# A change to a kernel

A Trainium2 kernel in raw Bass. Each change is traced through the code before it is run; then its result is given, and at the end why.

## The inputs

From the reference program:

~~~python
kernel_name = 'mk_xattn_ffn_d1_seqx_r4_b9a22c'
~~~

The reference program's inputs, by name, type and shape:

~~~text
x: float32 [4, 512, 512]
ctx_1024: float32 [4, 512, 256]
L0_xattn_Wq: float32 [512, 512]
L0_xattn_bq: float32 [512]
L0_xattn_Wk: float32 [256, 512]
L0_xattn_bk: float32 [512]
L0_xattn_Wv: float32 [256, 512]
L0_xattn_bv: float32 [512]
L0_xattn_Wkv_dca: float32 [256, 1024]
L0_xattn_bkv_dca: float32 [1024]
L0_xattn_qn_w: float32 [32]
L0_xattn_qn_b: float32 [32]
L0_xattn_kn_w: float32 [32]
L0_xattn_kn_b: float32 [32]
L0_xattn_kn_dca_w: float32 [32]
L0_xattn_kn_dca_b: float32 [32]
L0_xattn_Wo: float32 [512, 512]
L0_xattn_bo: float32 [512]
L0_ffn_lut: float32 [16]
L0_ffn_gate_idx: int32 [1376, 512]
L0_ffn_up_idx: int32 [1376, 512]
L0_ffn_down_idx: int32 [512, 1376]
~~~

## The kernel

This version passes the check below. Parts that the changes do not touch are left out, as marked.

~~~python
from contextlib import ExitStack
import concourse.bass as bass
from concourse import mybir
# ... lines 4 to 10 stand in the diff
P = 128
B, S, D = 4, 512, 512
KD = 256
H, HD = 16, 32
DCA = 16
INTER = 1376
NLUT = 16
T = S // P
KQ, KC = D // P, KD // P
G = H * HD // P
HG = P // HD
HALF = H // 2
NU = 2 * T
NS = T * H // 2
NR = 2 * G * T
# ... lines 26 to 40 stand in the diff
PRODUCTS = ([("gate_up", i) for i in range(0, 5)] + [("down", 0, 0), ("down", 0, 2)]
            + [("gate_up", i) for i in range(5, 9)] + [("down", 1, 0), ("down", 1, 2)]
            + [("gate_up", i) for i in range(9, IT)] + [("down", 2, 0), ("down", 2, 2)])
FFN_SLOT = dict(zip([1, 3, 5, 7, 9] + [S_ONE + m for m in (2, 5, 8, 11, 14, 17, 20, 22, 25, 27)] + [S_SHIFT, S_SHIFT + 1], PRODUCTS))
# ... lines 45 to 51 stand in the diff
TURN_AT = {4: 0, 5: 1, 10: 2, 11: 3}
def nth(batch, per, k):
    base, ahead = batch
    return base * per + (ahead * per + k)
def xattn_ffn(nc, A, out):
    nc.disable_value_cache = True
    ctx = ExitStack()
    with ctx:
        def sb(name, shape, dt):
            return ctx.enter_context(nc.sbuf_tensor(name, shape, dt))
        wf_hi = sb("wf_hi", [P, WCOLS], F16)
        wf_lo = sb("wf_lo", [P, WCOLS], F16)
        wq = [sb(f"wq{i}", [P, KQ, D], F16) for i in range(2)]
        wk = [sb(f"wk{i}", [P, KC, D], F16) for i in range(2)]
        wv = [sb(f"wv{i}", [P, KC, D], F16) for i in range(2)]
        wd = [sb(f"wd{i}", [P, KC, 2 * D], F16) for i in range(2)]
        wo = [sb(f"wo{i}", [P, G, D], F16) for i in range(2)]
        b16 = {n: sb("b16_" + n, [P, D], F16) for n in ("q", "k", "d", "o")}
# ... lines 70 to 83 stand in the diff
        xvar = sb("xvar", [P, 2, 2], F32)
        xrstd = sb("xrstd", [P, 2, 2], F32)
        hvar = sb("hvar", [P, 2, H], F32)
        hrstd = sb("hrstd", [P, 2, H], F32)
        nmax = sb("nmax", [P, 2, T, H], F32)
# ... lines 89 to 96 stand in the diff
            a = at[0]
            at[0] += n
            assert at[0] <= words, at[0]
            return arena[:, a:a + n]
        def tiles16(n):
            return [cut(n * S // 2).bitcast(F16).rearrange("p (k s) -> p k s", k=n) for _ in range(2)]
        xs = [cut(D) for _ in range(2)]
        blk = [cut(H * 96 // 2).bitcast(F16).rearrange("p (h c) -> p h c", h=H) for _ in range(2)]
# ... lines 105 to 112 left out
        a_end = at[0]
        sd = arena[:, a_p:a_p + T * H * DCA].rearrange("p (r k) -> p r k", k=DCA)
        at[0] = a_p
        cT = tiles16(KC)
        c0 = {n: [cut(KC * P // 2).bitcast(F16).rearrange("p (k s) -> p k s", k=KC) for _ in range(2)] for n in "md"}
        at[0] = a_end - KQ * S
        xT2 = tiles16(KQ)
        assert at[0] == a_end
        kT = cut(H * S // 2).bitcast(F16).rearrange("p (h s) -> p h s", h=H)
        xT = tiles16(KQ)
        a_x = at[0]
        x2 = cut(T * D).rearrange("p (t n) -> p t n", t=T)
        a_h = at[0]
# ... lines 126 to 132 stand in the diff
        st_kv = [cut(KC * D) for _ in range(2)]
        st_o = cut(G * D)
        at[0] = a_stage + 6144
        st_d = cut(KC * 2 * D)
        assert at[0] <= a_end - KQ * S
        pat = [blk[i].rearrange("p h c -> p (h c)")[:, 0:HALF * HD].rearrange("p (h c) -> p h c", h=HALF) for i in range(2)]
# ... lines 139 to 166 stand in the diff
            def row(name, lo, hi):
                return A[name][lo:hi].rearrange("(o n) -> o n", o=1)
            def load_x(batch, t, src):
                sp.dma_start(xs[t % 2], src).then_inc(s[f"x_in{t % 2}"], 16)
            flat = A["x"].rearrange("b s n -> (b s n)")
# ... lines 172 to 189 stand in the diff
                sp.dma_start(lnw[key][DCA:P, :], row(name, 0, HD).to_broadcast([P - DCA, HD])).then_inc(s["small_in"], 16)
            for key, name in (("kw0", "kn_dca_w"), ("kb0", "kn_dca_b")):
                sp.dma_start(lnw[key][0:DCA, :], row(name, 0, HD).to_broadcast([DCA, HD])).then_inc(s["small_in"], 16)
            sp.dma_start(st_d.rearrange("p (k n) -> p k n", k=KC),
# ... lines 194 to 221 stand in the diff
                    sp.wait_ge(s["out_stored"], sp.snap(b * (16 * T)))
                sp.dma_start(x2, A["x"][bass.ds(b, 1)].rearrange("a (t p) n -> p (a t) n", p=P)).then_inc(s["res_in"], 16)
            def store(b, static):
                val = (lambda v: v) if static else sp.snap
                for t in range(T):
                    dst = tile_of(flat_out, val(xaddr(b, 0, t)))
                    sp.wait_ge(s["down_evac"], val(b * (3 * T) + (2 * T + t + 1)))
                    sp.dma_start(dst, x2[:, t, :]).then_inc(s["out_stored"], 16)
            def batch(b, first):
                val = (lambda v: v) if first else sp.snap
                src = [tile_of(flat, val(xaddr(b, 1, t))) for t in range(T)]
                if not first:
                    sp.wait_ge(s["hsum_set"], val(b * NU + NU))
# ... lines 235 to 251 left out
        def _(pool):
# ... lines 253 to 257 left out
            def link(ins):
                n[0] += 1
                ins.then_inc(s["pool_chain"], 1)
                pool.wait_ge(s["pool_chain"], n[0])
            pool.memset(mhalf[:, :], -0.5).then_inc(s["ident_set"], 1)
            link(pool.memset(ident[:, :], 0.0))
            pool.affine_select(out=ident[:, :], in_=ident[:, :], compare_op=ALU.not_equal, fill=1.0, base=0,
                               pattern=[[-1, P]], channel_multiplier=1).then_inc(s["ident_set"], 1)
            link(pool.memset(ident_h[:, :], 0.0))
            pool.affine_select(out=ident_h[:, :], in_=ident_h[:, :], compare_op=ALU.not_equal, fill=1.0, base=0,
                               pattern=[[-1, P]], channel_multiplier=1).then_inc(s["ident_set"], 1)
            pool.memset(ones[:, :], 1.0 / 64)
            link(pool.memset(ones_m[:, :], 1.0 / 64))
            link(pool.memset(ones_d[:, :], 0.0))
            pool.memset(ones_m[:, 0:DCA], 0.0)
            pool.memset(ones_d[:, 0:DCA], 1.0 / 64).then_inc(s["ident_set"], 1)
            link(pool.memset(pat[0], 0.0))
            link(pool.memset(pat[1], 0.0))
            for j in range(HALF):
                for i in range(2):
# ... lines 278 to 299 stand in the diff
                    m = rows(it)
                    pool.wait_ge(s["h_set"], nth(f, IT, it + 1))
                    take_wait()
                    pool.tensor_scalar(hT[0][0:m, it % RING, :], sg[it % 2][0:m, :], 1.0, 0.0, ALU.mult, ALU.add)\
                        .then_inc(s["h_hi"], 1)
            def norm(kind, t, bt):
                i = t % 2
                pool.wait_ge(s[f"var{kind}"], nth(bt, T, t + 1))
                pool.tensor_tensor(xrstd[:, kind - 1, i:i + 1], xvar[:, kind - 1, i:i + 1], mhalf[:, 0:1],
                                   ALU.pow).then_inc(s[f"rstd{kind}"], 1)
            def bias(b_):
                if b_ in "kd":
                    pool.wait_ge(s["b_cent"], "kd".index(b_) + 1)
# ... lines 313 to 316 left out
                pool.tensor_tensor(b16[b_][64:P, :], st_b[b_][64:P, :], b16[b_][64:P, :], ALU.subtract).then_inc(s["bias_set"], 1)
                pool.wait_ge(s["bias_set"], "qkdo".index(b_) + 1)
            def split_context(bt):
                pool.wait_ge(s["cT_lo"], nth(bt, 1, 1))
                take_wait()
                for i in range(2):
                    pool.memset(c0["m"][i], 0.0)
                    last = pool.memset(c0["d"][i], 0.0)
# ... lines 325 to 327 left out
                for i in range(2):
                    pool.tensor_scalar(c0["m"][i][:, :, DCA:P], cT[i][:, :, DCA:P], 1.0, 0.0, ALU.mult, ALU.add)
                    last = pool.tensor_scalar(c0["d"][i][:, :, 0:DCA], cT[i][:, :, 0:DCA], 1.0, 0.0, ALU.mult, ALU.add)
# ... lines 331 to 334 left out
            def core(a, before, between, nxt, prev):
                def rstd(u):
                    pool.wait_ge(s["hvar_set"], nth(a, NU, u + 1))
                    pool.tensor_tensor(hrstd[:, u % 2, :], hvar[:, u % 2, :], mhalf[:, :], ALU.pow).then_inc(s["hrstd_set"], 1)
                def scale(u):
                    w, bb = ((lnw["qw"], lnw["qb"]) if u < T else (lnw["kw0"], lnw["kb0"]) if u == T
                             else (lnw["kw"], lnw["kb"]))
                    v3 = heads(qn[u % 2])
                    pool.wait_ge(s["qc_set"], nth(a, NU, u + 1))
                    pool.tensor_tensor(v3, v3, w[:, :].unsqueeze(1).to_broadcast([P, H, HD]), ALU.mult).then_inc(s["mul_set"], 1)
                    pool.wait_ge(s["mul_set"], nth(a, NU, u + 1))
                    pool.tensor_tensor(v3, v3, bb[:, :].unsqueeze(1).to_broadcast([P, H, HD]), ALU.add).then_inc(s["qn_set"], 1)
                rstd(0)
                if prev is not None:
                    tail(prev)
                else:
                    for b_ in "kdo":
                        bias(b_)
                for u in range(NU + 2):
                    before(u)
                    if u + 1 < NU:
                        rstd(u + 1)
                    if u < NU:
                        scale(u)
                    if u == 0:
                        split_context(a)
                    between(u)
                for slot in range(S_ONE, S_TWO):
                    before(slot)
                    between(slot)
                for n_ in range(G * T):
                    if nxt is not None and n_ in NORM_AT:
# ... lines 367 to 378 stand in the diff
            core((B - 1, 0), nothing, ffn_of((B - 2, 0)), None, (B - 2, 0))
            tail((B - 1, 0))
            for piece in FFN:
# ... lines 382 to 408 stand in the diff
                    m = rows(it)
                    act.wait_ge(s["gate_done"], nth(f, IT, it + 1))
                    if it >= 2:
                        act.wait_ge(s["h_lo"], nth(f, IT, it - 1))
                    act.activation(sg[it % 2][0:m, :], ps[0:m, FB, :], ACT.Tanh, scale=0.5 / WS).then_inc(s["tanh_set"], 1)
            def turn(kind, t, bt):
                act.wait_ge(s[f"ps{kind}"], nth(bt, T, t + 1))
                bank = LB[kind - 1][t]
                act.activation((xT if kind == 1 else xT2)[0][:, :, t * P:(t + 1) * P],
                               ps[:, bank, :].rearrange("p (k s) -> p k s", k=KQ), ACT.Copy).then_inc(s[f"hi{kind}"], 1)
            def context_hi(bt):
                act.wait_ge(s["ctx_in"], nth(bt, 16, 16))
                act.activation(cT[0].rearrange("p k s -> p (k s)"), ctx_raw, ACT.Copy).then_inc(s["cT_hi"], 1)
# ... lines 422 to 429 left out
            def core(a, between, nxt, prev):
# ... lines 431 to 433 left out
                def block_hi(u):
# ... lines 435 to 437 left out
                    src = heads(qn[u % 2])
# ... lines 439 to 442 left out
                def block_out(u):
                    act.wait_ge(s["blk_ps"], nth(a, 2 * NU, 2 * u + 1))
                    dst = qT if u < T else kT
# ... lines 446 to 464 left out
                for m in range(NS):
                    t, p = divmod(m, H // 2)
                    act.wait_ge(s["max_set"], nth(a, NS, m + 1))
                    for j in range(2):
                        h = 2 * p + j
                        sc = ps[:, SC + 2 * (m % 3) + j, DCA:S]
                        last = act.activation(sc, sc, ACT.Exp, bias=nmax[:, 0, t, h:h + 1], accum_out=den[:, 0, t, h:h + 1])
# ... lines 472 to 483 left out
                for half in range(2):
                    last = act.activation(qT[96:P, half * HALF, :], ps16(AB)[96:P, half * S:(half + 1) * S], ACT.Copy)
# ... lines 486 to 510 left out
            act.wait_ge(s["w_cent"], 2)
            act.activation(fl(wk[0]), st_kv[0], ACT.Copy, scale=WS)
            act.activation(fl(wv[0]), st_kv[1], ACT.Copy, scale=WS).then_inc(s["w_hi"], 1)
            square((0, 0), 0)
            square((0, 0), 1)
            act.wait_ge(s["w_cent"], 3)
            act.activation(fl(wd[0]), st_d, ACT.Copy, scale=WS).then_inc(s["w_hi"], 1)
            act.wait_ge(s["wo_in"], 16)
            act.activation(fl(wo[0]), st_o, ACT.Copy, scale=WS).then_inc(s["w_hi"], 1)
            act.wait_ge(s["pat_ps"], 2)
            for t in range(T):
                for half in range(2):
# ... lines 523 to 531 stand in the diff
            core((B - 1, 0), ffn_of((B - 2, 0)), None, (B - 2, 0))
            tail((B - 1, 0))
            for piece in FFN:
                ffn((B - 1, 0), piece)
        @block.vector
        def _(dve):
            n = [0]
            def take_wait():
                dve.memset(idle[:, 0:1], 0.0)
            def link(ins):
                n[0] += 1
                ins.then_inc(s["dve_chain"], 1)
                dve.wait_ge(s["dve_chain"], n[0])
            def centre(v):
                r = v.shape[1]
# ... lines 547 to 583 stand in the diff
                dve.tensor_tensor(hT[1][0:m, it % RING, :], sg[it % 2][0:m, :], hT[0][0:m, it % RING, :], ALU.subtract)\
                   .then_inc(s["h_lo"], 1)
            def ffn(f, piece):
                if piece[0] == "gate_up":
                    it = piece[1]
                    m = rows(it)
                    g = sg[it % 2][0:m, :]
                    dve.wait_ge(s["tanh_set"], nth(f, IT, it + 1))
                    dve.scalar_tensor_tensor(out=g, in0=g, scalar=1.0, in1=ps[0:m, FB, :], op0=ALU.add, op1=ALU.mult)\
                       .then_inc(s["gate_used"], 1)
                    dve.wait_ge(s["gate_used"], nth(f, IT, it + 1))
                    dve.wait_ge(s["up_done"], nth(f, IT, it + 1))
# ... lines 596 to 599 left out
                else:
                    _, grp, t0 = piece
# ... lines 602 to 607 left out
            def norm(kind, t, bt):
                i, kk = t % 2, kind - 1
                src, dst = (xs[i], xs[i]) if kind == 1 else (x2[:, t, :], ln2[t])
                if kind == 1:
                    dve.wait_ge(s[f"x_in{i}"], nth(bt, 8 * T, 16 * (t // 2 + 1)))
                else:
                    dve.wait_ge(s["x2_set"], nth(bt, T, t + 1))
                if t >= 2:
                    dve.wait_ge(s[f"xn{kind}"], nth(bt, T, t - 1))
                dve.bn_stats(stat[:, kk, i, :], src).then_inc(s[f"stat{kind}"], 1)
                dve.wait_ge(s[f"stat{kind}"], nth(bt, T, t + 1))
                take_wait()
                dve.bn_aggr(mv[:, kk, i, :], stat[:, kk, i, :]).then_inc(s[f"mean{kind}"], 1)
                dve.wait_ge(s[f"mean{kind}"], nth(bt, T, t + 1))
                dve.tensor_scalar(xvar[:, kk, i:i + 1], mv[:, kk, i, 1:2], EPS_X, None, ALU.add).then_inc(s[f"var{kind}"], 1)
                dve.wait_ge(s[f"rstd{kind}"], nth(bt, T, t + 1))
                dve.tensor_scalar(dst, src, mv[:, kk, i, 0:1], xrstd[:, kk, i:i + 1], ALU.subtract, ALU.mult)\
                   .then_inc(s[f"xn{kind}"], 1)
            def turn(kind, t, bt):
                dve.wait_ge(s[f"hi{kind}"], nth(bt, T, t + 1))
                cols = slice(t * P, (t + 1) * P)
# ... lines 629 to 663 left out
            def core(a, between, nxt, prev):
                def block_lo(u):
                    dve.wait_ge(s["blk_hi"], nth(a, NU, u + 1))
                    o = blk[u % 2]
                    c_0 = 2 * HD if u < T else HD
                    dve.tensor_tensor(o[:, :, c_0:c_0 + HD], heads(qn[u % 2]), o[:, :, 0:HD], ALU.subtract).then_inc(s["blk_set"], 1)
                def block_out(u):
                    dve.wait_ge(s["blk_ps"], nth(a, 2 * NU, 2 * u + 2))
                    dst = qT if u < T else kT
# ... lines 673 to 712 left out
                for w in range(2):
                    last = dve.tensor_copy(caug[:, :, :, w, 0], shift[:, w, :, :])
                last.then_inc(s["c_hi"], 1)
                dve.wait_ge(s["c_hi"], nth(a, 1, 1))
                for w in range(2):
                    last = dve.tensor_tensor(caug[:, :, :, w, 1], shift[:, w, :, :], caug[:, :, :, w, 0], ALU.subtract)
# ... lines 719 to 734 left out
                            turn(1, TURN_AT[n_], nxt)
                    between(S_TWO + n_)
                attn_lo(G - 1)
            fl = lambda a: a[:, :, :].rearrange("p k n -> p (k n)")
            def low(dst, src, hi):
                return dve.scalar_tensor_tensor(out=dst, in0=src, scalar=WS, in1=hi, op0=ALU.mult, op1=ALU.subtract)
            def bias(b_):
                link(dve.tensor_scalar(st_b[b_], st_b[b_], WS, None, ALU.mult))
                link(dve.tensor_scalar(b16[b_][:, :], st_b[b_], 1.0, None, ALU.mult))
                dve.tensor_tensor(b16[b_][64:P, :], st_b[b_][64:P, :], b16[b_][64:P, :], ALU.subtract).then_inc(s["bias_set"], 1)
            dve.wait_ge(s["pat_set"], 1)
            norm(1, 0, (0, 0))
            norm(1, 1, (0, 0))
            dve.wait_ge(s["wq_in"], 16)
            centre(heads(st_q)).then_inc(s["w_cent"], 1)
            n_small = 4 + 2 + 4 + 2 + 2
            dve.wait_ge(s["small_in"], 16 * n_small)
            dve.wait_ge(s["w_cent"], 1)
            link(centre(heads(st_b["q"])))
            bias("q")
            turn(1, 0, (0, 0))
            turn(1, 1, (0, 0))
            dve.wait_ge(s["w_hi"], 1)
            low(fl(wq[1]), st_q, fl(wq[0])).then_inc(s["w_lo"], 1)
# ... lines 759 to 762 left out
            dve.wait_ge(s["wkv_in"], 32)
            centre(heads(st_kv[0])).then_inc(s["w_cent"], 1)
            dve.wait_ge(s["wd_in"], 16)
            dk = st_d.rearrange("p (k n) -> p k n", k=KC)
            dve.wait_ge(s["w_cent"], 2)
            link(centre(heads(dk[:, 0, 0:D])))
            centre(heads(dk[:, 1, 0:D])).then_inc(s["w_cent"], 1)
            dve.wait_ge(s["w_cent"], 3)
            for b_ in "kd":
                last = centre(heads(st_b[b_]))
                last.then_inc(s["b_cent"], 1)
# ... lines 774 to 784 stand in the diff
            low(fl(wv[1]), st_kv[1], fl(wv[0])).then_inc(s["w_lo"], 1)
            normalise((0, 0), 0)
            dve.wait_ge(s["w_hi"], 3)
            low(fl(wd[1]), st_d, fl(wd[0])).then_inc(s["w_lo"], 1)
# ... lines 789 to 796 stand in the diff
            core((B - 1, 0), ffn_of((B - 2, 0)), None, (B - 2, 0))
            tail((B - 1, 0))
            tail_end((B - 1, 0))
            for piece in FFN:
                ffn((B - 1, 0), piece)
        @block.tensor
        def _(pe):
            pe.wait_ge(s["pat_set"], 1)
            pe.wait_ge(s["ident_set"], 4)
            for i in range(2):
                for j in range(HALF):
                    last = pe.transpose(ps16(TB + i)[96:P, j * P:(j + 1) * P], pat[i][:, j, :], ident_h[:, :])
                last.then_inc(s["pat_ps"], 1)
            def product(dst, terms, wait=None):
# ... lines 811 to 816 left out
                for i, (l, r) in enumerate(todo):
                    last = pe.matmul(dst, l, r, start=(i == 0), stop=(i == len(todo) - 1))
                return last
            both = lambda f: [f(0), f(1)]
            def ffn(f, piece):
                wf = (wf_hi, wf_lo)
                if piece[0] == "gate_up":
                    it = piece[1]
                    m = rows(it)
                    if it == 0:
# ... lines 827 to 837 stand in the diff
                    lo, hi = DOWN[grp]
                    if t0 == 0:
                        pe.wait_ge(s["h_lo"], nth(f, IT, hi))
                        pe.wait_ge(s["h_set"], nth(f, IT, (5, 9, IT)[grp]))
                    for t in (t0, t0 + 1):
                        if t >= 2 and grp < 2:
# ... lines 844 to 851 stand in the diff
                pe.wait_ge(s[f"xn{kind}"], nth(bt, T, t + 1))
                if t >= 2 and kind == 1:
                    pe.wait_ge(s["lo1"], nth(bt, T, t - 1))
                for k in range(KQ):
                    last = pe.transpose(ps[:, bank, k * P:(k + 1) * P], src[:, k * P:(k + 1) * P], ident[:, :])
                last.then_inc(s[f"ps{kind}"], 1)
            def tail(b):
                pe.wait_ge(s["aT_lo"], nth(b, G, G))
# ... lines 860 to 868 left out
            def core(a, between, nxt, prev):
                def project(u):
                    t = u % T
                    cols = slice(t * P, (t + 1) * P)
# ... lines 873 to 898 left out
                def transpose_blocks(u):
                    pe.wait_ge(s["blk_set"], nth(a, NU, u + 1))
                    for half in range(2):
                        if u:
                            pe.wait_ge(s["blk_act" if half == 0 else "blk_dve"], nth(a, NU, u))
                        for j in range(HALF):
                            last = pe.transpose(ps16(TB + half)[0:96, j * P:(j + 1) * P], blk[u % 2][:, half * HALF + j, :], ident_h[:, :])
# ... lines 906 to 921 left out
                for m in range(NS):
# ... lines 923 to 925 left out
                    for j in range(2):
                        h = 2 * p + j
                        last = pe.matmul(ps[:, SC + 2 * (m % 3) + j, :], qT[0:96, h, t * P:(t + 1) * P], kT[0:96, h, :], start=True, stop=True)
# ... lines 929 to 934 left out
                for half in range(2):
                    for t in range(T):
                        last = pe.transpose(ps16(AB)[96:P, half * S + t * P:half * S + (t + 1) * P],
# ... lines 938 to 941 left out
                def scores_t(n_):
# ... lines 943 to 945 left out
                    for p in range(2):
# ... lines 947 to 949 left out
                        for j in range(2):
                            h = g * HG + 2 * p + j
                            last = pe.matmul(ps[:, SC + 2 * (r % 2) + j, :], kT[:, h, kt * P:(kt + 1) * P], qT[:, h, :], start=True, stop=True)
                        last.then_inc(s["ST_done"], 1)
                def weigh_values(n_):
                    g, kt = divmod(n_, T)
                    pe.wait_ge(s["probs_set"], nth(a, NR, 2 * n_ + 2))
                    if kt == 0 and g >= 2:
                        pe.wait_ge(s["aT_lo"], nth(a, G, g - 1))
                    for j in range(HG):
                        h = g * HG + j
                        last = pe.matmul(ps[j * HD:(j + 1) * HD, AB + g % 2, :], v_sb[:, kt, h * HD:(h + 1) * HD], probs[n_ % 2][:, j, :],
                                         start=(kt == 0), stop=(kt == T - 1), tile_position=(0, j * HD))
                    last.then_inc(s["pv_done"], 1)
                for n_ in range(G * T + 1):
                    if n_ < G * T:
                        scores_t(n_)
# ... lines 967 to 972 stand in the diff
            for t in range(T):
# ... lines 974 to 981 stand in the diff
            core((B - 1, 0), ffn_of((B - 2, 0)), None, (B - 2, 0))
            tail((B - 1, 0))
            tail_end((B - 1, 0))
            for piece in FFN:
                ffn((B - 1, 0), piece)
def kernel(**inputs):
    import numpy as np
# ... lines 989 to 991 left out
    src = {k.replace("L0_xattn_", "").replace("L0_ffn_", ""): np.asarray(v) for k, v in inputs.items()}
# ... lines 993 to 1002 left out
    bias = np.concatenate([src["bk"], src["bv"]]).reshape(H, 2, HD)
# ... lines 1004 to 1010 left out
    down = np.pad(src["down_idx"].T, ((0, IT * P - INTER), (0, 0))).reshape(IT, P, D).transpose(1, 0, 2).reshape(P, IT * D)
# ... lines 1012 to 1016 left out
~~~

## The check

Each version is built for the chip and then run in the instruction-level simulator with its race detector on. The run must end, and the outputs must be finite and agree with the reference within bounds. A version can fail by a data race, a semaphore race, a deadlock, NaN or inf, wrong values, a read of memory that it has not written, or a refusal by the build. The simulator fills memory that was never written with NaN and refuses most reads of bytes that still belong to an earlier tile. The race detector takes semaphore waits and drains, with what follows from them, as order. Queue order serves between TensorE's matmuls and transposes, except in the row-tile case below; on another engine it does not order a compute instruction's write after an earlier compute instruction's read, whatever the distance. It also counts as data races, when nothing orders them, two engines on one PSUM bank and 32-partition quadrant, reads included; two matmuls from different row tiles of one tiling mode into one bank and quadrant; and two Pool instructions in which different Q7 cores both read or both write the same 16 partitions, the cores being counted from each operand's start partition. A wait on an engine's compute instruction covers its earlier compute instructions. Most reads of SBUF or PSUM bytes last written under another tensor's name are refused, padding included.

## Change 1, to the kernel above

~~~diff
--- before.py
+++ after.py
@@ -4,7 +4,6 @@
 F32 = mybir.dt.float32
 F16 = mybir.dt.float16
 I32 = mybir.dt.int32
-U16 = mybir.dt.uint16
 ALU = mybir.AluOpType
 ACT = mybir.ActivationFunctionType
 AX_X = mybir.AxisListType.X
@@ -26,15 +25,23 @@
 IT = -(-INTER // P)
 LAST = INTER - (IT - 1) * P
 WCOLS = 2 * KQ * INTER + IT * D
-UP0, DN0 = KQ * INTER, 2 * KQ * INTER
-NCH = 40
-CH = WCOLS // NCH
+NCH = 3 * IT
+NJ, NR4 = 4, 4
+STAGES, EARLY = 4, 4
 QK_SCALE = float(HD) ** -0.5
 WS = 256.0
 EPS_X, EPS_H = 1e-5, 1e-6
 RING = 5
 DOWN = ((0, 4), (4, 8), (8, IT))
-assert NCH * CH == WCOLS and T == 4
+assert NJ * NR4 == NLUT and T == 4
+def block_at(it):
+    return WCOLS if it == IT else it * (2 * KQ * P + D)
+def gate_up_at(which, i, it):
+    return block_at(it) + (which * KQ + i) * (P if it < IT - 1 else LAST)
+def down_at(it):
+    return block_at(it + 1) - D
+CHUNKS = [span for it_ in range(IT) for span in (
+    (block_at(it_), gate_up_at(1, 0, it_)), (gate_up_at(1, 0, it_), down_at(it_)), (down_at(it_), block_at(it_ + 1)))]
 S_ONE = NU + 2
 S_SHIFT = S_ONE + NS
 S_TWO = S_SHIFT + 2
@@ -45,7 +52,8 @@
 FFN_SLOT.update({slot + 1: ("low", p[1]) for slot, p in list(FFN_SLOT.items()) if p[0] == "gate_up"})
 FFN = [FFN_SLOT[slot] for slot in sorted(FFN_SLOT)]
 LOOKUP_SLOT = {slot: c for c, slot in enumerate(
-    list(range(S_ONE)) + [S_ONE + i * NS // 20 for i in range(20)] + [S_SHIFT, S_SHIFT + 1] + [S_TWO + 2 * i for i in range(8)])}
+    list(range(S_ONE)) + [S_ONE + 3 * i + 1 for i in range(10)] + [S_SHIFT]
+    + [S_TWO + n_ for n_ in (0, 1, 2, 3, 6, 7, 8, 9, 12, 13, 14, 15)])}
 assert len(FFN) == len(PRODUCTS) + IT and len(LOOKUP_SLOT) == NCH
 AUG = ((0, 1, HG), (0, HG, HALF), (HALF, HALF + 1, H))
 NORM_AT = {2: 0, 3: 1, 8: 2, 9: 3}
@@ -70,14 +78,11 @@
         ones = sb("ones", [P, P], F16)
         ones_m = sb("ones_m", [P, P], F16)
         ones_d = sb("ones_d", [P, P], F16)
-        bvm, bvd, bvs = (sb(n, [P, G], F32) for n in ("bvm", "bvd", "bvs"))
+        bvs = sb("bvs", [P, G], F32)
         lnw = {n: sb("ln_" + n, [P, HD], F32) for n in ("qw", "qb", "kw", "kb", "kw0", "kb0")}
         ident = sb("ident", [P, P], F32)
         ident_h = sb("ident_h", [P, P], F16)
-        lut = sb("lut", [P, NLUT], F32)
-        lut_d = sb("lut_d", [P, NLUT // 2], F32)
         mhalf = sb("mhalf", [P, H], F32)
-        cmean = sb("cmean", [P, 64], F32)
         idle = sb("idle", [P, 5], F32)
         stat = sb("stat", [P, 2, 2, 6], F32)
         mv = sb("mv", [P, 2, 2, 2], F32)
@@ -89,8 +94,7 @@
         den = sb("den", [P, 2, T, H], F32)
         shift = sb("shift", [P, 2, T, H], F32)
         caug = sb("caug", [P, T, H, 2, 2], F16)
-        l_spare = sb("l_spare", [P, CH], F32)
-        words = 50 * 512
+        words = 51 * 512
         arena = sb("arena", [P, words], F32)
         at = [0]
         def cut(n):
@@ -126,7 +130,7 @@
         hT = tiles16(RING)
         ln2 = [arena[:, a_h + i * D:a_h + (i + 1) * D] for i in range(T)]
         sg = [cut(D) for _ in range(2)]
-        assert at[0] == words
+        assert at[0] == words - 512
         aT = [[qT[:, HG * g + i, :] for g in range(G)] for i in range(2)]
         at[0] = a_stage
         st_q = cut(KQ * D)
@@ -139,28 +143,42 @@
         at[0] = a_x
         st_b = {n: cut(D) for n in "qkdo"}
         at[0] = a_x
-        l_leaf = [cut(CH) for _ in range(8)]
-        l_w = [l_leaf[0], cut(CH), l_spare[:, :]]
-        l_idx = [cut(CH).bitcast(I32) for _ in range(2)]
-        l_b0 = [cut(CH // 2).bitcast(U16) for _ in range(2)]
-        l_m = [cut(CH // 2).bitcast(U16) for _ in range(3)]
+        wide = lambda: cut(NR4 * 256).bitcast(F16)
+        oh_late = [wide() for _ in range(2)]
+        l_rep = [wide() for _ in range(2)]
+        l_oh = [wide() for _ in range(2)] + oh_late
+        assert at[0] == words
+        at[0] = a_end - KQ * S
+        cmean = cut(64)
+        bvm, bvd = cut(G), cut(G)
+        STEP = block_at(1)
+        l_idx = [wf_lo[:, i * 2 * STEP:(i + 1) * 2 * STEP].bitcast(I32) for i in range(STAGES)]
+        c_at = WCOLS - D
+        l_c = [wf_lo[:, c_at + i * P:c_at + (i + 1) * P].rearrange("p (q k) -> p q k", q=NJ) for i in range(2)]
+        l_small = wf_lo[:, c_at + 2 * P:WCOLS].bitcast(F32)
+        eye4, eye4b = l_small[:, 0:32], l_small[:, 32:64]
+        lut_w, lut_l, l_j = (l_small[:, 64 + 4 * i:68 + 4 * i] for i in range(3))
+        lut_h = l_small[:, 76:78].bitcast(F16)
+        assert STAGES * 2 * STEP <= c_at
         ps = ctx.enter_context(nc.psum_tensor("ps", [P, 8, 512], F32))
         SC, VB, TB, AB, FB = 0, 0, 2, 4, 6
         LB = ((FB, FB + 1, FB, FB + 1), (TB, TB + 1, FB, FB + 1))
         ps16 = lambda bank: ps[:, bank, :].bitcast(F16)
-        names = """wq_in wkv_in wd_in wo_in small_in lut_in idx_in0 idx_in1
+        names = """wq_in wkv_in wd_in wo_in small_in lut_in idx_in0 idx_in1 idx_in2 idx_in3
+            idx_16 rep_in0 rep_in1
             ident_set pat_set pat_ps pat_copied pool_chain dve_chain w_hi w_cent b_cent w_lo bias_set lut_ready
-            b0_set mask_set leaf_act leaf_pool pair_a pair_b tree_a tree_b l_selected l_hi l_lo
+            oh_set oh_used l_out
             x_in0 x_in1 ctx_in res_in out_stored cT_hi cT_lo c0_zero c0_set
             stat1 mean1 var1 rstd1 xn1 ps1 hi1 lo1 stat2 mean2 var2 rstd2 xn2 ps2 hi2 lo2
             proj_done v_done v_evac sq_set hsum_set hvar_set hrstd_set qc_set mul_set qn_set blk_hi blk_set blk_ps blk_act blk_dve
             S_done max_set S_exp dca_max sd_set ed_set den_set ln_set shift_set c_hi c_set aug_ps aug_act aug_dve
             ST_done probs_set pv_done aT_hi aT_lo wo_done x2_set
-            gate_done up_done tanh_set gate_used h_set h_hi h_lo down_done down_evac""".split()
+            gate_done up_done tanh_set gate_used h_set h_hi h_lo down_done down_evac""".split() + [f"idx_out{it}" for it in range(IT)]
         s = {n: ctx.enter_context(nc.semaphore(n)) for n in names}
         heads = lambda a: a.rearrange("p (h d) -> p h d", d=HD)
         rows = lambda it: P if it < IT - 1 else LAST
         down_bank = lambda grp, t: TB + t % 2 if grp == 2 and t >= 2 else FB + t % 2
+        idx16 = nc.dram_tensor("idx16", (P, WCOLS), F16, kind="Internal").ap()
         block = ctx.enter_context(nc.Block())
         @block.sync
         def _(sp):
@@ -172,18 +190,46 @@
             flat_out = out.rearrange("b s n -> (b s n)")
             tile_of = lambda a, first: a[bass.ds(first, P * D)].rearrange("(p n) -> p n", n=D)
             xaddr = lambda base, ahead, t: base * (S * D) + (ahead * (S * D) + t * (P * D))
+            def load_idx(it):
+                if it >= STAGES:
+                    sp.wait_ge(s["idx_16"], it - STAGES + 1)
+                m = rows(it)
+                gate_up = A["idx"][:, 0:2 * KQ * INTER].rearrange("p (i n) -> p i n", i=2 * KQ)[:, :, it * P:it * P + m]
+                down = A["idx"][:, 2 * KQ * INTER + it * D:2 * KQ * INTER + (it + 1) * D]
+                dst = l_idx[it % STAGES]
+                sp.dma_start(dst[:, 0:2 * KQ * m].rearrange("p (i n) -> p i n", i=2 * KQ), gate_up).then_inc(s[f"idx_in{it % STAGES}"], 16)
+                sp.dma_start(dst[:, 2 * KQ * m:2 * KQ * m + D], down).then_inc(s[f"idx_in{it % STAGES}"], 16)
+            def store_idx(it):
+                cols = slice(block_at(it), block_at(it + 1))
+                sp.wait_ge(s["idx_16"], it + 1)
+                sp.dma_start(idx16[:, cols], wf_hi[:, cols]).then_inc(s[f"idx_out{it}"], 16)
+                if it + STAGES < IT:
+                    load_idx(it + STAGES)
+            def load_rep(c):
+                lo, hi = CHUNKS[c]
+                if c % 3 == 0:
+                    sp.wait_ge(s[f"idx_out{c // 3}"], 16)
+                if c >= 2:
+                    sp.wait_ge(s["oh_set"], NJ * (c - 1))
+                src = idx16[:, lo:hi].rearrange("(g k) n -> k g n", g=NR4)
+                for r in range(NR4):
+                    dst = l_rep[c % 2][r * 32:(r + 1) * 32, 0:NR4 * (hi - lo)].rearrange("p (g n) -> p g n", g=NR4)
+                    sp.dma_start(dst, src).then_inc(s[f"rep_in{c % 2}"], 16)
             for t in range(2):
                 load_x((0, 0), t, tile_of(flat, xaddr(0, 0, t)))
             sp.dma_start(st_q.rearrange("p (k n) -> p k n", k=KQ),
                          A["Wq"].rearrange("(k p) n -> p k n", p=P)).then_inc(s["wq_in"], 16)
+            load_idx(0)
             for i, n in enumerate(("Wk", "Wv")):
                 sp.dma_start(st_kv[i].rearrange("p (k n) -> p k n", k=KC),
                              A[n].rearrange("(k p) n -> p k n", p=P)).then_inc(s["wkv_in"], 16)
-            sp.dma_start(lut[:, :], row("lut", 0, NLUT).to_broadcast([P, NLUT])).then_inc(s["lut_in"], 16)
+            lut_of = A["lut"].rearrange("(q r) -> r q", r=NR4)
+            for r in range(NR4):
+                sp.dma_start(lut_w[r * 32:(r + 1) * 32, :], lut_of[r:r + 1, :].to_broadcast([32, NJ])).then_inc(s["lut_in"], 16)
             for n, src in (("q", row("bq", 0, D)), ("k", row("bk", 0, D)), ("d", row("bkv_dca", 0, D)), ("o", row("bo", 0, D))):
                 sp.dma_start(st_b[n], src.to_broadcast([P, D])).then_inc(s["small_in"], 16)
-            sp.dma_start(bvm[:, :], A["bv"]).then_inc(s["small_in"], 16)
-            sp.dma_start(bvd[:, :], A["bvd"]).then_inc(s["small_in"], 16)
+            sp.dma_start(bvm, A["bv"]).then_inc(s["small_in"], 16)
+            sp.dma_start(bvd, A["bvd"]).then_inc(s["small_in"], 16)
             for key, name in (("qw", "qn_w"), ("qb", "qn_b"), ("kw", "kn_w"), ("kb", "kn_b")):
                 sp.dma_start(lnw[key][:, :], row(name, 0, HD).to_broadcast([P, HD])).then_inc(s["small_in"], 16)
             for key, name in (("kw0", "kn_w"), ("kb0", "kn_b")):
@@ -194,28 +240,33 @@
                          A["Wkv_dca"].rearrange("(k p) n -> p k n", p=P)).then_inc(s["wd_in"], 16)
             sp.dma_start(st_o.rearrange("p (k n) -> p k n", k=G),
                          A["Wo"].rearrange("(k p) n -> p k n", p=P)).then_inc(s["wo_in"], 16)
-            for c in range(2):
-                sp.dma_start(l_idx[c], A["idx"][:, c * CH:(c + 1) * CH]).then_inc(s[f"idx_in{c}"], 16)
             for t in range(2, T):
                 sp.wait_ge(s["ps1"], t - 1)
                 load_x((0, 0), t, tile_of(flat, xaddr(0, 0, t)))
+            for it in range(1, STAGES):
+                load_idx(it)
+            for it in range(EARLY):
+                store_idx(it)
+            load_rep(0)
+            load_rep(1)
             sp.wait_ge(s["w_lo"], 5)
             sp.dma_start(ctx_raw.rearrange("p (k n) -> p k n", k=KC),
                          A["ctxT"][0].rearrange("(k p) n -> p k n", p=P)).then_inc(s["ctx_in"], 16)
             for c in range(2, NCH):
-                sp.wait_ge(s["mask_set"], c - 1)
-                sp.dma_start(l_idx[c % 2], A["idx"][:, c * CH:(c + 1) * CH]).then_inc(s[f"idx_in{c % 2}"], 16)
-                if c == NCH - 12:
+                if EARLY + c - 2 < IT:
+                    store_idx(EARLY + c - 2)
+                if c == 14:
                     sp.wait_ge(s["hsum_set"], NU)
                     for t in range(2):
                         load_x((0, 1), t, tile_of(flat, xaddr(0, 1, t)))
-                if c == NCH - 3:
+                if c == 26:
                     for t in range(2, T):
                         sp.wait_ge(s["ps1"], T + t - 1)
                         load_x((0, 1), t, tile_of(flat, xaddr(0, 1, t)))
+                load_rep(c)
             def load_residual(b, first, last):
                 if first:
-                    sp.wait_ge(s["l_lo"], NCH)
+                    sp.wait_ge(s["oh_used"], NJ * NCH)
                 elif last:
                     sp.wait_ge(s["out_stored"], 16 * T * (B - 1))
                 else:
@@ -278,22 +329,25 @@
                     link(pool.memset(pat[i][:, j, 4 * j:4 * j + 2], 1.0))
                 link(pool.memset(pat[0][0:DCA, j, 4 * j:4 * j + 2], 0.0))
                 link(pool.memset(pat[0][0:DCA, j, 4 * j + 2:4 * j + 4], 1.0))
-            pool.memset(cmean[:, 0:1], 0.0).then_inc(s["pat_set"], 1)
-            def lookup_leaves(c):
-                pool.wait_ge(s["b0_set"], c + 1)
-                if c:
-                    pool.wait_ge(s["l_selected"], c)
-                else:
-                    pool.wait_ge(s["lut_ready"], 2)
-                    pool.wait_ge(s["bias_set"], 4)
-                for j in range(4, 8):
-                    last = pool.tensor_scalar(l_leaf[j], l_b0[c % 2], lut_d[:, j:j + 1], lut[:, 2 * j:2 * j + 1],
-                                              ALU.mult, ALU.add)
-                last.then_inc(s["leaf_pool"], 1)
-            def lookup_low(c):
-                cols = slice(c * CH, (c + 1) * CH)
-                pool.wait_ge(s["l_hi"], c + 1)
-                pool.tensor_tensor(wf_lo[:, cols], l_w[c % 3], wf_hi[:, cols], ALU.subtract).then_inc(s["l_lo"], 1)
+            pool.memset(idle[:, 0:1], 0.0).then_inc(s["pat_set"], 1)
+            def convert(it):
+                lo, hi = block_at(it), block_at(it + 1)
+                pool.wait_ge(s[f"idx_in{it % STAGES}"], 32 * (it // STAGES + 1))
+                pool.tensor_copy(wf_hi[:, lo:hi], l_idx[it % STAGES][:, 0:hi - lo]).then_inc(s["idx_16"], 1)
+            def lookup_constants():
+                for q in range(NJ):
+                    for r in range(NR4):
+                        pool.memset(l_j[r * 32:(r + 1) * 32, q:q + 1], float(NR4 * q + r))
+                pool.tensor_tensor(eye4, ident[:, 0:32], ident[:, 32:64], ALU.add)
+                link(pool.tensor_tensor(eye4b, ident[:, 64:96], ident[:, 96:128], ALU.add))
+                pool.wait_ge(s["lut_in"], 16 * NR4)
+                pool.tensor_tensor(eye4, eye4, eye4b, ALU.add)
+                link(pool.tensor_scalar(lut_w, lut_w, WS, 0.0, ALU.mult, ALU.add))
+                link(pool.tensor_scalar(lut_h, lut_w, 1.0, 0.0, ALU.mult, ALU.add))
+                link(pool.tensor_tensor(lut_l, lut_w, lut_h, ALU.subtract))
+                eyes = eye4.unsqueeze(1).to_broadcast([P, NJ, 32])
+                pool.tensor_tensor(l_c[0], eyes, lut_h.unsqueeze(2).to_broadcast([P, NJ, 32]), ALU.mult)
+                pool.tensor_tensor(l_c[1], eyes, lut_l.unsqueeze(2).to_broadcast([P, NJ, 32]), ALU.mult).then_inc(s["lut_ready"], 1)
             def ffn(f, piece):
                 if piece[0] == "gate_up":
                     it = piece[1]
@@ -367,12 +421,16 @@
                         norm(1, NORM_AT[n_], nxt)
                     before(S_TWO + n_)
                     between(S_TWO + n_)
-            for t in range(T):
-                norm(1, t, (0, 0))
             nothing = lambda slot: None
-            core((0, 0), lambda slot: lookup_leaves(LOOKUP_SLOT[slot]) if slot in LOOKUP_SLOT else None,
-                 lambda slot: lookup_low(LOOKUP_SLOT[slot] - 1) if LOOKUP_SLOT.get(slot, 0) else None, (0, 1), None)
-            lookup_low(NCH - 1)
+            norm(1, 0, (0, 0))
+            norm(1, 1, (0, 0))
+            lookup_constants()
+            convert(0)
+            norm(1, 2, (0, 0))
+            norm(1, 3, (0, 0))
+            for it in range(1, EARLY):
+                convert(it)
+            core((0, 0), lambda slot: convert(EARLY + slot) if EARLY + slot < IT else None, nothing, (0, 1), None)
             ffn_of = lambda f: lambda slot: ffn(f, FFN_SLOT[slot]) if slot in FFN_SLOT else None
             with pool.Fori(0, B - 2) as b:
                 core((b, 1), nothing, ffn_of((b, 0)), (b, 2), (b, 0))
@@ -382,27 +440,11 @@
                 ffn((B - 1, 0), piece)
         @block.scalar
         def _(act):
-            def lookup_leaves(c):
-                act.wait_ge(s["b0_set"], c + 1)
-                if c == 0:
-                    act.wait_ge(s["lut_ready"], 2)
-                    act.wait_ge(s["bias_set"], 4)
-                if c >= 3:
-                    act.wait_ge(s["l_lo"], c - 2)
-                for j in (0, 1, 3, 2):
-                    if c and j:
-                        act.wait_ge(s["tree_a" if j == 2 else "pair_a"], c)
-                    last = act.activation(l_w[c % 3] if j == 0 else l_leaf[j], l_b0[c % 2], ACT.Identity,
-                                          scale=lut_d[:, j:j + 1], bias=lut[:, 2 * j:2 * j + 1])
-                last.then_inc(s["leaf_act"], 1)
-            def lookup_high(c):
-                act.wait_ge(s["l_selected"], c + 1)
-                act.activation(wf_hi[:, c * CH:(c + 1) * CH], l_w[c % 3], ACT.Copy).then_inc(s["l_hi"], 1)
-            def lookup(c):
-                if c:
-                    lookup_high(c - 1)
-                if c + 1 < NCH:
-                    lookup_leaves(c + 1)
+            def lookup_out(c):
+                lo, hi = CHUNKS[c]
+                act.wait_ge(s["oh_used"], NJ * (c + 1))
+                act.activation(wf_hi[:, lo:hi], ps[:, FB, 0:hi - lo], ACT.Copy)
+                act.activation(wf_lo[:, lo:hi], ps[:, FB + 1, 0:hi - lo], ACT.Copy).then_inc(s["l_out"], 1)
             def ffn(f, piece):
                 if piece[0] == "gate_up":
                     it = piece[1]
@@ -523,9 +565,8 @@
                     act.activation(kT[96:P, half * HALF:(half + 1) * HALF, t * P:(t + 1) * P],
                                    ps16(TB + min(t, 1))[96:P, :].rearrange("p (h s) -> p h s", h=HALF), ACT.Copy)\
                        .then_inc(s["pat_copied"], 1)
-            lookup_leaves(0)
-            core((0, 0), lambda slot: lookup(LOOKUP_SLOT[slot]) if slot in LOOKUP_SLOT else None, (0, 1), None)
-            lookup_high(NCH - 1)
+            core((0, 0), lambda slot: lookup_out(LOOKUP_SLOT[slot] - 1) if LOOKUP_SLOT.get(slot, 0) else None, (0, 1), None)
+            lookup_out(NCH - 1)
             ffn_of = lambda f: lambda slot: ffn(f, FFN_SLOT[slot]) if slot in FFN_SLOT else None
             with act.Fori(0, B - 2) as b:
                 core((b, 1), ffn_of((b, 0)), (b, 2), (b, 0))
@@ -547,37 +588,18 @@
                 link(dve.tensor_reduce(cmean[:, 0:r], v, AX_X, ALU.add))
                 link(dve.tensor_scalar(cmean[:, 0:r], cmean[:, 0:r], 1.0 / HD, None, ALU.mult))
                 return dve.tensor_tensor(v, v, cmean[:, 0:r].unsqueeze(2).to_broadcast([P, r, HD]), ALU.subtract)
-            low16 = lambda c: l_idx[c % 2].bitcast(U16).rearrange("p (n e) -> p n e", e=2)[:, :, 0]
-            def lookup_bit0(c):
-                dve.wait_ge(s[f"idx_in{c % 2}"], 16 * (c // 2 + 1))
-                if c >= 2:
-                    dve.wait_ge(s["leaf_act"], c - 1)
-                    dve.wait_ge(s["leaf_pool"], c - 1)
-                dve.tensor_scalar(l_b0[c % 2], low16(c), 1, None, ALU.bitwise_and).then_inc(s["b0_set"], 1)
-            def lookup(c):
-                if c + 1 < NCH:
-                    lookup_bit0(c + 1)
-                if c:
-                    dve.wait_ge(s["l_selected"], c)
-                for i in range(3):
-                    last = dve.tensor_scalar(l_m[i], low16(c), 2 << i, None, ALU.bitwise_and)
-                last.then_inc(s["mask_set"], 1)
-                w = l_w[c % 3]
-                L = l_leaf
-                dve.wait_ge(s["mask_set"], c + 1)
-                dve.wait_ge(s["leaf_act"], c + 1)
-                dve.copy_predicated(w, l_m[0], L[1])
-                dve.copy_predicated(L[2], l_m[0], L[3]).then_inc(s["pair_a"], 1)
-                dve.wait_ge(s["leaf_pool"], c + 1)
-                dve.copy_predicated(L[4], l_m[0], L[5])
-                dve.copy_predicated(L[6], l_m[0], L[7]).then_inc(s["pair_b"], 1)
-                dve.wait_ge(s["pair_a"], c + 1)
-                dve.copy_predicated(w, l_m[1], L[2]).then_inc(s["tree_a"], 1)
-                dve.wait_ge(s["pair_b"], c + 1)
-                dve.copy_predicated(L[4], l_m[1], L[6]).then_inc(s["tree_b"], 1)
-                dve.wait_ge(s["tree_a"], c + 1)
-                dve.wait_ge(s["tree_b"], c + 1)
-                dve.copy_predicated(w, l_m[2], L[4]).then_inc(s["l_selected"], 1)
+            def one_hot(c):
+                lo, hi = CHUNKS[c]
+                n_ = NR4 * (hi - lo)
+                dve.wait_ge(s[f"rep_in{c % 2}"], 16 * NR4 * (c // 2 + 1))
+                if c == 0:
+                    dve.wait_ge(s["lut_ready"], 1)
+                    dve.wait_ge(s["bias_set"], 4)
+                for q in range(NJ):
+                    if c:
+                        dve.wait_ge(s["oh_used"], NJ * (c - 1) + q + 1)
+                    dve.tensor_scalar(l_oh[q][:, 0:n_], l_rep[c % 2][:, 0:n_], l_j[:, q:q + 1], None, ALU.is_equal)\
+                       .then_inc(s["oh_set"], 1)
             def ffn_low(f, it):
                 m = rows(it)
                 dve.wait_ge(s["h_hi"], nth(f, IT, it + 1))
@@ -774,11 +796,7 @@
                 dve.wait_ge(s["b_cent"], "kd".index(b_) + 1)
             dve.tensor_scalar(lnw["qw"][:, :], lnw["qw"][:, :], QK_SCALE, None, ALU.mult)
             dve.tensor_scalar(lnw["qb"][:, :], lnw["qb"][:, :], QK_SCALE, None, ALU.mult)
-            link(dve.tensor_tensor(bvs[:, :], bvm[:, :], bvd[:, :], ALU.add))
-            dve.wait_ge(s["lut_in"], 16)
-            link(dve.tensor_scalar(lut[:, :], lut[:, :], WS, None, ALU.mult))
-            lp = lut[:, :].rearrange("p (j e) -> p j e", e=2)
-            dve.tensor_tensor(lut_d[:, :], lp[:, :, 1], lp[:, :, 0], ALU.subtract).then_inc(s["lut_ready"], 2)
+            link(dve.tensor_tensor(bvs[:, :], bvm, bvd, ALU.add))
             variance((0, 0), 0)
             dve.wait_ge(s["w_hi"], 2)
             low(fl(wk[1]), st_kv[0], fl(wk[0])).then_inc(s["w_lo"], 1)
@@ -789,8 +807,7 @@
             dve.wait_ge(s["w_hi"], 4)
             low(fl(wo[1]), st_o, fl(wo[0])).then_inc(s["w_lo"], 1)
             variance((0, 0), 1)
-            lookup_bit0(0)
-            core((0, 0), lambda slot: lookup(LOOKUP_SLOT[slot]) if slot in LOOKUP_SLOT else None, (0, 1), None)
+            core((0, 0), lambda slot: one_hot(LOOKUP_SLOT[slot]) if slot in LOOKUP_SLOT else None, (0, 1), None)
             ffn_of = lambda f: lambda slot: ffn(f, FFN_SLOT[slot]) if slot in FFN_SLOT else None
             with dve.Fori(0, B - 2) as b:
                 core((b, 1), ffn_of((b, 0)), (b, 2), (b, 0))
@@ -827,11 +844,11 @@
                         pe.wait_ge(s["lo2"], nth(f, T, T))
                     if it in (5, 9):
                         pe.wait_ge(s["down_evac"], nth(f, 3 * T, T * (1 if it == 5 else 2)))
-                    for o, c_0, used, done in ((0, 0, "gate_used", "gate_done"), (1, UP0, "h_set", "up_done")):
+                    for o, used, done in ((0, "gate_used", "gate_done"), (1, "h_set", "up_done")):
                         if it:
                             pe.wait_ge(s[used], nth(f, IT, it))
                         product(ps[0:m, FB + o, :],
-                                [(both(lambda a_: wf[a_][:, c_0 + i * INTER + it * P:c_0 + i * INTER + it * P + m]),
+                                [(both(lambda a_: wf[a_][:, gate_up_at(o, i, it):gate_up_at(o, i, it) + m]),
                                   both(lambda a_: xT2[a_][:, i, :])) for i in range(KQ)]).then_inc(s[done], 1)
                 elif piece[0] == "down":
                     _, grp, t0 = piece
@@ -844,8 +861,20 @@
                             pe.wait_ge(s["down_evac"], nth(f, 3 * T, grp * T + t - 1))
                         product(ps[:, down_bank(grp, t), :],
                                 [(both(lambda a_: hT[a_][0:rows(i), i % RING, t * P:(t + 1) * P]),
-                                  both(lambda a_: wf[a_][0:rows(i), DN0 + i * D:DN0 + (i + 1) * D])) for i in range(lo, hi)])\
+                                  both(lambda a_: wf[a_][0:rows(i), down_at(i):down_at(i) + D])) for i in range(lo, hi)])\
                             .then_inc(s["down_done"], 1)
+            def look_up(c):
+                lo, hi = CHUNKS[c]
+                w = hi - lo
+                if c:
+                    pe.wait_ge(s["l_out"], c)
+                for q in range(NJ):
+                    pe.wait_ge(s["oh_set"], NJ * c + q + 1)
+                    for a_ in range(2):
+                        for g in range(NR4):
+                            last = pe.matmul(ps[g * 32:(g + 1) * 32, FB + a_, 0:w], l_c[a_][:, q, :], l_oh[q][:, g * w:(g + 1) * w],
+                                             start=(q == 0), stop=(q == NJ - 1), tile_position=(0, g * 32))
+                    last.then_inc(s["oh_used"], 1)
             def turn(kind, t, bt):
                 src = xs[t % 2] if kind == 1 else ln2[t]
                 bank = LB[kind - 1][t]
@@ -967,6 +996,8 @@
                     if n_:
                         weigh_values(n_ - 1)
                     if nxt is not None and n_ in TURN_AT:
+                        if prev is None:
+                            pe.wait_ge(s["l_out"], max(c for slot, c in LOOKUP_SLOT.items() if slot < S_TWO + n_))
                         turn(1, TURN_AT[n_], nxt)
                     if n_ < G * T:
                         between(S_TWO + n_)
@@ -974,8 +1005,9 @@
                 turn(1, t, (0, 0))
             pe.wait_ge(s["w_lo"], 1)
             pe.wait_ge(s["bias_set"], 1)
-            core((0, 0), lambda slot: None, (0, 1), None)
-            pe.wait_ge(s["l_lo"], NCH)
+            core((0, 0), lambda slot: look_up(LOOKUP_SLOT[slot] - 1) if LOOKUP_SLOT.get(slot, 0) else None, (0, 1), None)
+            look_up(NCH - 1)
+            pe.wait_ge(s["l_out"], NCH)
             ffn_of = lambda f: lambda slot: ffn(f, FFN_SLOT[slot]) if slot in FFN_SLOT else None
             with pe.Fori(0, B - 2) as b:
                 core((b, 1), ffn_of((b, 0)), (b, 2), (b, 0))
~~~

### Trace

1. Hunks in the diff's order.
   - Constants: `NCH = 3 * IT`, `NJ`, `NR4`, `STAGES`, `EARLY`, and a block layout through `block_at`, `gate_up_at`, `down_at`, `CHUNKS`.
   - `LOOKUP_SLOT`: new slots for 33 chunks.
   - Tensors: `lut`, `lut_d`, `cmean`, `bvm`, `bvd`, `l_spare` go as tensors. The arena grows to 51*512 words.
   - Arena overlay at `a_x`: `oh_late`, `l_rep`, `l_oh`. `cmean`, `bvm`, `bvd` go to `a_end - KQ * S`. `l_idx`, `l_c`, `l_small` are views of `wf_lo`.
   - Semaphores: `idx_16`, `rep_in*`, `oh_set`, `oh_used`, `l_out`, `idx_out*`. DRAM scratch `idx16`.
   - SP: `load_idx`, `store_idx`, `load_rep`, and the loop over chunks.
   - Pool: `convert`, `lookup_constants`, and convert calls in the slots.
   - ACT: `lookup_out`. DVE: `one_hot`. PE: `look_up` into banks 6 and 7, and new weight columns in `ffn`.

2. Layout. IT = 11, LAST = 96, WCOLS = 11008 + 5632 = 16640. Blocks 0 to 9 have 1536 columns; block 10 runs from 15360 to 16640, which is 8*96 + 512 = 1280. Chunks are at most 512 wide, one bank of fp32. `LOOKUP_SLOT` has 10 + 10 + 1 + 12 = 33 entries, equal to NCH. The `ffn` columns use the same functions as `CHUNKS`. This closes.

3. Arena. From `a_x`, `x2` takes 2048 words, `hT` 2560 and `sg` 1024, so 5632, which ends at words - 512. Six `wide()` cuts take 6144 and end at `words`. The two `oh_late` cuts cover the four `st_b` tiles. `one_hot(0)` waits for `bias_set` 4 before its first write, after the last bias. `l_rep` lies past `st_b`. This closes.

4. Lookup arithmetic. `l_rep` partition r*32+k, group g holds the index of partition g*32+k. `l_j` holds 4q+r. `l_c` holds lut value (q, r) on a repeated 32x32 identity, so four q steps sum exactly one entry into partitions g*32+k. The column position (0, g*32) matches the output's start partition, as the Trainium skill's TensorE page requires, and each g writes its own quadrant with its own `start`. All four tiles use the full row range, so no row tiles differ. The value is sound.

5. Progress. `load_rep(0)` needs `idx_out0`, whose store needs `convert(0)`; its indices are loaded early. `convert(1)` to `convert(3)` follow norms of tiles 2 and 3, which SP loads before `load_idx(1)`. `lookup_constants` waits for `lut_in` 64, from four DMAs issued before any `ps1` wait. Pool reaches its bias work before slot 0, so `bias_set` 4 arrives. No cycle shows in the printed lines.

6. `wf_hi`. `convert(it)` writes the block, `store_idx` reads it, `load_rep` of the block's first chunk waits for `idx_out` 16, and `lookup_out` writes only after that chunk's products. The store's read is therefore complete before the overwrite. Closed by `sp.wait_ge(s[f"idx_out{c // 3}"], 16)`.

7. `wf_lo`. Stage i of `l_idx` is `wf_lo[:, i * 2 * STEP:(i + 1) * 2 * STEP]`, so stage 0 is columns 0 to 3071 and carries blocks 0, 4 and 8. `lookup_out(0)` writes `wf_lo[:, 0:512]`. Is every later use of stage 0 finished by then?
   - `load_idx(8)` is issued inside `store_idx(4)`, in SP's loop at c = 2, after `idx_16` reaches 5. It overwrites columns 0 to 3071.
   - `convert(8)` is Pool's call at slot 4, as `EARLY + slot` = 8. It reads those columns.
   - `lookup_out(0)` is ACT's call at slot 1, since `LOOKUP_SLOT[1] - 1` = 0. Its only printed wait is `oh_used` 4.

8. Following `oh_used` 4 back: `look_up(0)` waits for `oh_set` up to 4; `one_hot(0)` waits for `rep_in0` 64, `lut_ready` and `bias_set` 4. `load_rep(0)` precedes the loop in which `load_idx(8)` is issued. None of these follows from `load_idx(8)` landing or from `convert(8)` completing. `lookup_out` has no wait on `idx_16`.

9. Could ACT's own core work at slot 1 order it? Some of those lines are left out. `convert(8)` comes before Pool's `scale(4)`, after `scale(3)`. The `qn` and `blk` buffers are pairs, so Pool at slot 4 needs units handled by ACT near slots 1 and 2. An ACT wait at slot 1 for a completion of unit 4 would contradict that pairing. So the write to columns 0 to 511 is unordered with the DMA write of block 8's indices. If the DMA lands later, weight low parts become index bytes; if earlier, the indices are damaged. Both are consequences of one data race. Stage 1, columns 3072 to 6143, used for block 9 until slot 5, is met by chunk 6 at slot 7; only chunks 0 to 3 clearly collide.

10. Pool constants. `pool.memset(l_j[r * 32:(r + 1) * 32, q:q + 1], ...)` starts at partitions 0, 32, 64 and 96, so under the check's counting cores 0 and 1 write each range. The next instruction, `pool.tensor_tensor(eye4, ...)`, covers 128 partitions, so core 2 writes partitions 32 to 47, which core 0 wrote in the memset with r = 1. There is no `link` or wait between them. The earlier `norm(1, 1, (0, 0))` also writes `xrstd` on all 128 partitions directly before the memsets, with no wait. The Trainium skill's GPSIMD page says consecutive Pool instructions are no barrier between cores. The check counts different cores writing the same 16 partitions as a data race, though these bytes differ. This place is met earlier in the run than step 9.

11. Remaining places. `l_c` and `l_small` sit in the last 512 columns, which only `lookup_out(32)` overwrites, after all products. The turns into banks 6 and 7 wait for `l_out` of every chunk looked up so far, from `slot < S_TWO + n_`. `one_hot(c)` overwrites `l_oh[q]` after `oh_used` of the previous chunk. `load_rep(c)` overwrites `l_rep[c % 2]` after `oh_set` 4(c-1), that is, chunk c-2. `load_residual` waits for `oh_used` 132, past the last read of the overlay. These close.

12. Weighing. No build refusal or deadlock is expected. Two faults stand, both data races: the unlinked partial-partition memsets on Pool early in the run, and the reuse of `wf_lo` as index stages 0 while ACT already writes low weights there. The second would give wrong values too, but the race detector is expected to report first. The forecast is a data race.

Verdict before the run: it fails with a data race (chance of passing: 5 in 100).

### Result

The version was refused by the build.

~~~text
ValueError: Your last dimension for in_lut ap.ap=[[0, 32], [4, 4]] isn't contiguous! This results in O(n) DMAs for 1 element each. Fix or silence with `dma_start(..., allow_slow_non_contiguous=True)` or `with nc.allow_non_contiguous_dma(reason=...)`, which add [1, 1] padding
  line 1046, in kernel: xattn_ffn(nc, args, out)
  line 183, in xattn_ffn: @block.sync
  line 228, in _: sp.dma_start(lut_w[r * 32:(r + 1) * 32, :], lut_of[r:r + 1, :].to_broadcast([32, NJ])).then_inc(s["lut_in"], 16)
~~~

## Trying a fix

The build refuses `dma_start(lut_w[...], lut_of[r:r + 1, :].to_broadcast([32, NJ]))`. The change's `lut_of` is `"(q r) -> r q"` with r=4, so its row steps 4 elements over 4 entries, and the broadcast adds step 0 over 32 partitions: `[[0, 32], [4, 4]]`. A repair must read `lut` contiguously and pick every fourth entry on chip; a 16-word scratch beside `lut_h` fits, since `l_small` has 128 words and 78 are used. Steps 7, 8 and 10 of the trace also hold: the index stages meet early low weights, and Pool's quadrant memsets are unlinked. The stages can end at `c_at` instead. Also, `look_up(24)` and `look_up(28)` rewrite banks 6 and 7 after `turn` without waiting for `lo1`.

~~~diff
--- before.py
+++ after.py
@@ -153,6 +153,7 @@
         bvm, bvd = cut(G), cut(G)
         STEP = block_at(1)
-        l_idx = [wf_lo[:, i * 2 * STEP:(i + 1) * 2 * STEP].bitcast(I32) for i in range(STAGES)]
         c_at = WCOLS - D
+        idx_at = c_at - STAGES * 2 * STEP
+        l_idx = [wf_lo[:, idx_at + i * 2 * STEP:idx_at + (i + 1) * 2 * STEP].bitcast(I32) for i in range(STAGES)]
         l_c = [wf_lo[:, c_at + i * P:c_at + (i + 1) * P].rearrange("p (q k) -> p q k", q=NJ) for i in range(2)]
         l_small = wf_lo[:, c_at + 2 * P:WCOLS].bitcast(F32)
@@ -160,5 +161,6 @@
         lut_w, lut_l, l_j = (l_small[:, 64 + 4 * i:68 + 4 * i] for i in range(3))
         lut_h = l_small[:, 76:78].bitcast(F16)
-        assert STAGES * 2 * STEP <= c_at
+        lut_raw = l_small[:, 80:80 + NLUT]
+        assert idx_at >= 0
         ps = ctx.enter_context(nc.psum_tensor("ps", [P, 8, 512], F32))
         SC, VB, TB, AB, FB = 0, 0, 2, 4, 6
@@ -224,7 +226,5 @@
                 sp.dma_start(st_kv[i].rearrange("p (k n) -> p k n", k=KC),
                              A[n].rearrange("(k p) n -> p k n", p=P)).then_inc(s["wkv_in"], 16)
-            lut_of = A["lut"].rearrange("(q r) -> r q", r=NR4)
-            for r in range(NR4):
-                sp.dma_start(lut_w[r * 32:(r + 1) * 32, :], lut_of[r:r + 1, :].to_broadcast([32, NJ])).then_inc(s["lut_in"], 16)
+            sp.dma_start(lut_raw, row("lut", 0, NLUT).to_broadcast([P, NLUT])).then_inc(s["lut_in"], 16)
             for n, src in (("q", row("bq", 0, D)), ("k", row("bk", 0, D)), ("d", row("bkv_dca", 0, D)), ("o", row("bo", 0, D))):
                 sp.dma_start(st_b[n], src.to_broadcast([P, D])).then_inc(s["small_in"], 16)
@@ -336,12 +336,15 @@
                 pool.tensor_copy(wf_hi[:, lo:hi], l_idx[it % STAGES][:, 0:hi - lo]).then_inc(s["idx_16"], 1)
             def lookup_constants():
+                pool.wait_ge(s["rstd1"], 2)
                 for q in range(NJ):
                     for r in range(NR4):
-                        pool.memset(l_j[r * 32:(r + 1) * 32, q:q + 1], float(NR4 * q + r))
+                        link(pool.memset(l_j[r * 32:(r + 1) * 32, q:q + 1], float(NR4 * q + r)))
                 pool.tensor_tensor(eye4, ident[:, 0:32], ident[:, 32:64], ALU.add)
                 link(pool.tensor_tensor(eye4b, ident[:, 64:96], ident[:, 96:128], ALU.add))
-                pool.wait_ge(s["lut_in"], 16 * NR4)
-                pool.tensor_tensor(eye4, eye4, eye4b, ALU.add)
-                link(pool.tensor_scalar(lut_w, lut_w, WS, 0.0, ALU.mult, ALU.add))
+                link(pool.tensor_tensor(eye4, eye4, eye4b, ALU.add))
+                pool.wait_ge(s["lut_in"], 16)
+                by_r = lut_raw.rearrange("p (q r) -> p q r", r=NR4)
+                for r in range(NR4):
+                    link(pool.tensor_scalar(lut_w[r * 32:(r + 1) * 32, :], by_r[r * 32:(r + 1) * 32, :, r], WS, 0.0, ALU.mult, ALU.add))
                 link(pool.tensor_scalar(lut_h, lut_w, 1.0, 0.0, ALU.mult, ALU.add))
                 link(pool.tensor_tensor(lut_l, lut_w, lut_h, ALU.subtract))
@@ -443,4 +446,6 @@
             def lookup_out(c):
                 lo, hi = CHUNKS[c]
+                if lo <= idx_at < hi:
+                    act.wait_ge(s["idx_16"], IT)
                 act.wait_ge(s["oh_used"], NJ * (c + 1))
                 act.activation(wf_hi[:, lo:hi], ps[:, FB, 0:hi - lo], ACT.Copy)
@@ -1000,4 +1005,6 @@
                             pe.wait_ge(s["l_out"], max(c for slot, c in LOOKUP_SLOT.items() if slot < S_TWO + n_))
                         turn(1, TURN_AT[n_], nxt)
+                    if prev is None and n_ - 1 in TURN_AT and n_ not in TURN_AT:
+                        pe.wait_ge(s["lo1"], T + TURN_AT[n_ - 1] + 1)
                     if n_ < G * T:
                         between(S_TWO + n_)
~~~

The table load now has a contiguous row, and linked Pool copies select lut entry 4q+r. The stages cover columns 3840 to 16127, so chunk 7, written at slot 8, is the first to meet them, and it waits for `idx_16` 11, due at Pool's slot 6. The `lo1` waits of 6 and 8 come after turns already issued. The main risks are a deadlock through left-out lines and an arena overlay that cannot be checked in full. Chance of passing: 60 in 100.

The patched version passed the check.

The run confirms that the patch as a whole passes; it was not run on a chip, and no hunk was tested alone. The contiguous read cures the refusal. "must ... pick every fourth entry on chip" is false: adjacent entries with constants 4r+q also serve. Nor must the read be contiguous, since the message offers an explicit allowance for a strided one. The missing `lo1` order was a guess at left-out lines. Linking each `l_j` memset adds order, giving up their overlap; a link on the last suffices.

## Why change 1 failed

The deciding rule comes from the message: in raw Bass, as here, the builder refuses a DMA whose last dimension isn't contiguous unless this is explicitly allowed. The Trainium skill's DMA page gives the cost behind it: a strided last dimension lowers to one descriptor per element. Before the change, `row("lut", 0, NLUT)` was loaded whole and so had a last step of 1.

The trace in hindsight. Step 4 called the lookup "sound" from the values in `l_j` and `l_c` and never formed the access pattern of `lut_of[r:r + 1, :]`. Step 5 only counted those four DMAs towards `lut_in` 64. Step 12's "No build refusal" therefore had no basis and was false, and its forecast of a data race named the wrong kind of failure.

The two races named were not run on their own, since the build stopped first. Step 10's Pool hazard is likely: a memset starting at partition 32 and then a 128-partition write put cores 0 and 2 on partitions 32 to 47. The patched version keeps the memsets on Pool, waits for `rstd1` 2 before them and links them.

The `wf_lo` reuse of steps 7 to 9 is also likely. The patched version starts `l_idx` at `idx_at` = 16128 - 12288 = 3840. `lookup_out` for the chunk spanning 3584 to 4095 waits for `idx_16` 11, and earlier chunks end below 3840.

Step 11 checked that the turns wait for `l_out`, but not that the next `look_up` waits until the turn's result has been read. Whether left-out lines order that is not shown.

To carry over. When a change adds a DMA from a rearranged DRAM view, write out its [step, count] pairs and check that the last step is 1, or that a strided one is explicitly allowed, before relying on the DMA in a trace of order or values. If the layout is then changed to make it contiguous, recheck every constant paired with it.
